# State-space mixer block followed by two gated MLPs with layer norms

A Trainium2 kernel in raw Bass, and a series of changes to it. Each change is traced through the code, then its result is given.

The kernel runs one sequence of 1024 tokens through an input projection, a causal convolution, a chunked state-space recurrence over 8 chunks, an output projection, and then two gated MLPs in four stages. SP loads weight pairs and down tiles into two slots each, ACT rounds them to a high part, DVE or Pool subtracts to get the low part, and PE multiplies high and low parts in three passes. The second half of the input projection is interleaved with the chunk loop at the places listed in `BETWEEN`. PSUM banks are shared by name between phases. Each engine runs its own program in order, and counted semaphores such as `phi`, `plo`, `dhi`, `dlo`, `tap_dve` and `dec_exp` order the engines against one another.

## The inputs

The reference program's inputs, by name, type and shape:

~~~text
L0_attn_hidden_states: float32 [1, 1024, 512]
L0_attn_w_in: float32 [1284, 512]
L0_attn_conv_w: float32 [768, 4]
L0_attn_conv_b: float32 [768]
L0_attn_A_log: float32 [4]
L0_attn_D: float32 [4]
L0_attn_dt_bias: float32 [4]
L0_attn_w_out: float32 [512, 512]
L0_attn_ln1_w: float32 [512]
L0_attn_ln2_w: float32 [512]
L0_attn_gate_w: float32 [1792, 512]
L0_attn_up_w: float32 [1792, 512]
L0_attn_down_w: float32 [512, 1792]
L0_ffn_W_gate: float32 [1376, 512]
L0_ffn_W_up: float32 [1376, 512]
L0_ffn_W_down: float32 [512, 1376]
~~~

## The kernel

This version passes the check below. Parts that the changes do not touch are left out, as marked.

~~~python
from contextlib import ExitStack
import numpy as np
import concourse.bass as bass
from concourse import mybir
F32 = mybir.dt.float32
F32R = mybir.dt.float32r
ALU = mybir.AluOpType
ACT = mybir.ActivationFunctionType
P = 128
L = 1024
DM = 512
KT = DM // P
H = 4
NCH = L // P
NHALF = 2
CPH = NCH // NHALF
HT = L // NHALF
TAPS = 4
HALO = TAPS - 1
CONV = 6
EPS = 1e-5
NEVER = -1e30
F_MLP, F_FFN = 1792, 1376
T_MLP = F_MLP // P
T_FFN = -(-F_FFN // P)
IN_TILES = [("dt", 0), ("conv", 1), ("conv", 0), ("conv", 2), ("conv", 3), ("conv", 4),
            ("conv", 5), ("z", 0), ("z", 1), ("z", 2), ("z", 3), ("pad", 0)]
IN_PAIRS = len(IN_TILES) // 2
STAGES = [(IN_PAIRS, H, T_MLP, 0), (IN_PAIRS, H, T_MLP, 1),
          (IN_PAIRS + T_MLP, H + T_MLP, T_FFN, 0), (IN_PAIRS + T_MLP, H + T_MLP, T_FFN, 1)]
BASE = [0, T_MLP, 2 * T_MLP, 2 * T_MLP + T_FFN]
STEPS = 2 * (T_MLP + T_FFN)
U0 = NHALF * IN_PAIRS
CONSTS = 5
SOFT_STEPS = 24
BETWEEN = {(-1, 4): 0, (0, 0): 1, (0, 1): 2, (1, 0): 3, (1, 1): 4, (1, 2): 5,
           (2, 0): 6, (2, 1): 7, (2, 2): 8, (2, 3): 9, (2, 4): 10}
CONV_ORDER = [j for kind, j in IN_TILES if kind == "conv"]
IN_COUNT = len(IN_TILES) - 1
ATANH = [1.0 / (2 * n + 1) for n in range(8)]
def build(nc, x, pairs, downs, conv_w, conv_b, a_log, d_skip, dt_bias, ln1, ln2, out):
    ctx = ExitStack()
    with ctx:
        def sb(name, shape, dt=F32):
            return ctx.enter_context(nc.sbuf_tensor(name, shape, dt))
        def sem(name):
            return ctx.enter_context(nc.semaphore(name))
# ... lines 48 to 50 left out
        zs = sb("zs", [P, NHALF, H, HT])
        cin = sb("cin", [P, CONV, HALO + HT])
        xbc = sb("xbc", [P, NHALF, CONV, HT])
        wo_hi = sb("wo_hi", [P, H, DM], F32R)
        wo_lo = sb("wo_lo", [P, H, DM], F32R)
# ... lines 56 to 73 left out
        neg_a = sb("neg_a", [P, H])
        cw = sb("cw", [P, CONV, TAPS])
        cb = sb("cb", [P, CONV])
        half_neg = sb("half_neg", [P, 1])
        minus_one = sb("minus_one", [P, 1])
# ... lines 79 to 108 left out
        bank = [ctx.enter_context(nc.psum_tensor(f"bank{i}", [P, DM], F32)) for i in range(8)]
        B_IN = bank[0:2]
        B_S, B_D, B_E, B_Y, B_ST, B_O = bank[2:8]
        B_ACC = bank[2:6]
        B_BX = bank[1]
        B_NT = [bank[6], bank[7]]
        def in_bank(half, i):
            return B_IN[0 if half else i % 2]
        def x_bank(c):
            return [B_E, B_O, B_Y, B_ST][c] if c < CPH else [B_E, B_O][c % 2]
        def heads(b):
            return b[:, :].rearrange("p (h q) -> p h q", h=H)
# ... lines 121 to 126 left out
        phi, plo, pair_used, dhi, dlo, down_used = map(
            sem, ("pair_hi_rdy", "pair_lo_rdy", "pair_used", "down_hi_rdy", "down_lo_rdy", "down_used"))
        xsq, hsq, ms_rdy, rms_rdy, xn_rdy, xt_ps, xt_hi, xt_lo = map(
            sem, ("xsq", "hsq", "ms_rdy", "rms_rdy", "xn_rdy", "xt_ps", "xt_hi", "xt_lo"))
        first_hi, first_lo = sem("first_tile_hi"), sem("first_tile_lo")
        in_ps, in_free = sem("in_ps"), sem("in_free")
# ... lines 133 to 149 left out
        def per_head(t):
            return t.rearrange("p (a h) -> p a h", a=1).to_broadcast([P, CPH, H])
        def wait(eng, s, value):
            if not isinstance(value, int) or value > 0:
                eng.wait_ge(s, value)
        block = ctx.enter_context(nc.Block())
        @block.sync
        def _(sp):
# ... lines 158 to 160 left out
            def load_down(v, tile, slot):
                wait(sp, dlo, v - 1)
                sp.dma_start(down_raw[:, slot, :], downs[tile]).then_inc(down_in[slot], 16)
            for c in range(CPH):
                sp.dma_start(resid[:, c, :], x[c]).then_inc(x_in[c], 16)
                if c == 0:
                    sp.dma_start(ln_b[:, :], ln1.to_broadcast([P, DM])).then_inc(ln1_in, 16)
            load_pair(0, 0, 0)
            load_pair(1, 1, 1)
            for dst, src in ((cw[:, :, :], conv_w), (cb[:, :], conv_b),
                             (dtb_b[:, :], dt_bias.to_broadcast([P, H])),
                             (neg_a[:, :], a_log.to_broadcast([P, H])),
                             (dskip_b[:, :], d_skip.to_broadcast([P, H]))):
                sp.dma_start(dst, src).then_inc(consts_in, 16)
            for c in range(CPH, NCH):
                sp.dma_start(resid[:, c, :], x[c]).then_inc(x_in[c], 16)
            load_down(0, 0, 0)
            load_down(1, 1, 1)
            for u in range(2, U0 + 2):
                load_pair(u, u % IN_PAIRS if u < U0 else IN_PAIRS + u - U0, u % 2)
                if u == 9:
                    sp.wait_ge(xn_rdy, NCH)
                    sp.dma_start(ln_b[:, :], ln2.to_broadcast([P, DM])).then_inc(ln2_in, 16)
                if u == 7:
                    load_down(2, 2, 0)
                    load_down(3, 3, 1)
            load_down(H, H, 0)
            for s, (p0, d0, n, half) in enumerate(STAGES):
                b = BASE[s]
                looped = (n - 2) // 2
                with sp.Fori(0, looped) as i:
                    for j in range(2):
                        load_pair(i * 2 + (U0 + b + j + 2), i * 2 + (p0 + j + 2), (b + j) % 2)
                        load_down(i * 2 + (H + b + j + 1), i * 2 + (d0 + j + 1), (b + j + 1) % 2)
                for k in range(2 * looped, n):
                    g = b + k
                    following = STAGES[s + 1] if s + 1 < len(STAGES) else None
                    if k + 2 < n:
                        load_pair(U0 + g + 2, p0 + k + 2, g % 2)
                    elif following:
                        load_pair(U0 + g + 2, following[0] + k + 2 - n, g % 2)
                    if k + 1 < n:
                        load_down(H + g + 1, d0 + k + 1, (g + 1) % 2)
                    elif following:
# ... lines 205 to 216 left out
        def _(pool):
# ... lines 218 to 235 left out
            def rms_of(which, n, squares, count):
                pool.wait_ge(squares, count)
                pool.tensor_scalar(rms[:, which, count - 1:count], ssq[:, which, count - 1:count],
                                   1.0 / DM, EPS, ALU.mult, ALU.add).then_inc(ms_rdy, 1)
                pool.wait_ge(ms_rdy, n + 1)
                pool.tensor_tensor(rms[:, which, count - 1:count], rms[:, which, count - 1:count],
                                   half_neg[:, :], ALU.pow).then_inc(rms_rdy, 1)
# ... lines 243 to 256 left out
            def softplus(half):
                done = [SOFT_STEPS * half]
                def step(instruction):
                    instruction.then_inc(soft, 1)
                    done[0] += 1
                    pool.wait_ge(soft, done[0])
                v, e, t, p = (dv[:, i, :, :] for i in range(4))
                dt, a = dt_c[:, half, :, :], a_c[:, :, :]
                pool.wait_ge(dt_exp, half + 1)
                step(pool.tensor_scalar(t, e, 2.0, None, ALU.add))
                step(pool.tensor_tensor(t, t, minus_one[:, :].rearrange("p (c h) -> p c h", c=1)
                                        .to_broadcast([P, CPH, H]), ALU.pow))
                step(pool.tensor_tensor(e, e, t, ALU.mult))
                step(pool.tensor_tensor(t, e, e, ALU.mult))
                step(pool.tensor_scalar(p, t, ATANH[-1], None, ALU.mult))
                for c in ATANH[-2:0:-1]:
                    step(pool.tensor_scalar(p, p, c, None, ALU.add))
                    step(pool.tensor_tensor(p, p, t, ALU.mult))
                step(pool.tensor_scalar(p, p, ATANH[0], 2.0, ALU.add, ALU.mult))
                step(pool.tensor_tensor(p, p, e, ALU.mult))
                step(pool.tensor_scalar(v, v, 0.0, None, ALU.max))
                step(pool.tensor_tensor(dt, p, v, ALU.add))
                pool.wait_ge(nega_rdy, 1)
                step(pool.tensor_tensor(a, dt, per_head(neg_a[:, :]), ALU.mult))
                step(pool.tensor_copy(a_hl[:, half, :, 0, :], a))
                step(pool.tensor_tensor(a_hl[:, half, :, 1, :], a, a_hl[:, half, :, 0, :].bitcast(F32), ALU.subtract))
                assert done[0] == SOFT_STEPS * (half + 1)
            def out_weight_lo(v):
                pool.wait_ge(dhi, v + 1)
                pool.tensor_tensor(wo_lo[:, v, :], down_raw[:, v % 2, :], wo_hi[:, v, :].bitcast(F32), ALU.subtract)\
                    .then_inc(dlo, 1)
            def tri_times_a(n):
                half, c = divmod(n, CPH)
                pool.wait_ge(soft, SOFT_STEPS * (half + 1))
                wait(pool, e_ps, n)
                pool.tensor_tensor(
                    r_hl[:, :, :, :].rearrange("p s h q -> p (s h) q"),
                    tri[:, :].rearrange("p (a q) -> p a q", a=1).to_broadcast([P, 2 * H, P]),
                    a_hl[:, half, c, :, :].bitcast(F32).rearrange("p s (h a) -> p (s h) a", a=1)
                        .to_broadcast([P, 2 * H, P]),
                    ALU.mult).then_inc(r_rdy, 1)
            def decays(n):
                half, c = divmod(n, CPH)
                pool.wait_ge(dec_exp, n + 1)
                wait(pool, xs_rdy, n - 1)
                pool.tensor_tensor(to_end[:, n % 2, :], decay[:, :, P - 1], dt_c[:, half, c, :], ALU.mult)\
                    .then_inc(end_rdy, 1)
                pool.wait_ge(car_exp, n + 1)
                wait(pool, y_ps, n)
                pool.tensor_tensor(ce[:, :, :], carry[:, :, :],
                                   xbc[:, half, 2:CONV, c * P:(c + 1) * P], ALU.mult).then_inc(ce_rdy, 1)
            softplus(0)
            tri_times_a(0)
            out_weight_lo(0)
            out_weight_lo(1)
            tri_times_a(1)
            decays(0)
            out_weight_lo(2)
            out_weight_lo(3)
            for it in range(NCH + 1):
                if it + 2 < NCH:
                    tri_times_a(it + 2)
                if it + 1 < NCH:
                    decays(it + 1)
                if it == 1:
                    softplus(1)
                if 1 <= it:
                    rms_of(1, NCH + it - 1, hsq, it)
                    pool.wait_ge(hid_rdy, it)
                    pool.tensor_tensor(resid[:, it - 1, :], resid[:, it - 1, :], hid[:, :], ALU.add)\
                        .then_inc(hx_rdy, 1)
            for s in range(len(STAGES)):
                for t in range(CPH):
                    n = s * CPH + t
                    pool.wait_ge(mv_rdy, n + 1)
                    pool.tensor_scalar(rstd[:, t:t + 1], mv[:, t, 1:2], EPS, None, ALU.add)\
                        .then_inc(ve_rdy, 1)
                    on_act = s == len(STAGES) - 1 and t < CPH - 1
                    if on_act:
                        pool.tensor_scalar(shift[:, t:t + 1], mv[:, t, 0:1], -1.0, None, ALU.mult)\
                            .then_inc(minus_mean, 1)
                    pool.wait_ge(ve_rdy, n + 1)
                    pool.tensor_tensor(rstd[:, t:t + 1], rstd[:, t:t + 1], half_neg[:, :], ALU.pow)\
                        .then_inc(rstd_rdy, 1)
                    if on_act:
                        pool.wait_ge(minus_mean, t + 1)
                        pool.wait_ge(rstd_rdy, n + 1)
                        pool.tensor_tensor(shift[:, t:t + 1], shift[:, t:t + 1], rstd[:, t:t + 1], ALU.mult)\
                            .then_inc(shift_rdy, 1)
        @block.tensor
        def _(pe):
            def three(dst, w_hi, w_lo, m_hi, m_lo, start, stop):
                pe.matmul(dst, w_hi, m_hi, start=start, stop=False)
                pe.matmul(dst, w_hi, m_lo, start=False, stop=False)
                return pe.matmul(dst, w_lo, m_hi, start=False, stop=stop)
            def transpose_chunk(dst, src, signal):
                for k in range(KT):
                    last = pe.transpose(dst[:, k * P:(k + 1) * P], src[:, k * P:(k + 1) * P], ident[:, :])
                last.then_inc(signal, 1)
            def x_t(c):
                pe.wait_ge(xn_rdy, c + 1)
                if c >= CPH:
                    wait(pe, xt_lo, c - 1 if c >= CPH + 2 else CPH)
                transpose_chunk(x_bank(c), normed[:, c % 2, :], xt_ps)
            def project(half, i):
                u, j = half * IN_PAIRS + i // 2, i % 2
                n = half * IN_COUNT + i
                if n == 0:
                    pe.wait_ge(first_lo, 1)
# ... lines 366 to 372 left out
            def dt_t(half):
                pe.wait_ge(in_free, half * IN_COUNT + 1)
                wait(pe, dec_exp, 2 * half)
                for c in range(CPH):
                    last = pe.transpose(B_D[:, c * P:(c + 1) * P], dt_row[:, c * P:(c + 1) * P], ident[:, :])
                last.then_inc(dtt_ps, 1)
            def bx_t(n):
                half, c = divmod(n, CPH)
                pe.wait_ge(conv_rdy, half * CONV + 2)
                if n == 0:
                    pe.wait_ge(in_free, IN_COUNT - 1)
                wait(pe, bx_rdy, n)
                for i, tile in enumerate((1, 0)):
# ... lines 386 to 388 left out
            def flat(t):
                return t.rearrange("p h q -> p (h q)")
            def scores(n):
# ... lines 392 to 409 left out
                last.then_inc(e_ps, 1)
                pe.wait_ge(conv_rdy, (half + 1) * CONV)
                wait(pe, att_mul, n)
                pe.matmul(B_S[:, :], xbc[:, half, 1, tok], xbc[:, half, 2:CONV, tok], start=True, stop=True)\
                    .then_inc(s_ps, 1)
            def mix(n):
# ... lines 416 to 441 left out
            def h2_t(n):
                pe.wait_ge(h2_rdy, n + 1)
                pe.wait_ge(st_rdy, min(n + 3, NCH - 1))
                wait(pe, h2t_lo, n)
                transpose_chunk(B_ST, normed[:, n % 2, :], h2t_ps)
# ... lines 447 to 452 left out
            pe.wait_ge(xt_lo, CPH)
            for i in range(IN_COUNT):
                project(0, i)
                if i == 1:
                    dt_t(0)
                if i % 2 and i < 8:
                    x_t(CPH + i // 2)
            bx_t(0)
# ... lines 461 to 481 left out
            def gate_up(i, c, half):
                pe.wait_ge(plo, i * 2 + (c + U0 + 1))
                for j, (freed, signal) in enumerate(((silu_rdy, gate_ps), (g_rdy, up_ps))):
                    if c == 0 and j == 0:
                        pe.wait_ge(in_free, NHALF * IN_COUNT)
                    elif c == 0:
                        pe.wait_ge(bx_rdy, NCH)
# ... lines 489 to 494 left out
            def down(i, c, start, stop):
                pe.wait_ge(dlo, i * 2 + (c + H + 1))
                pe.wait_ge(g_lo_s, i * 2 + (c + 1))
                for t in range(CPH):
                    tok = slice(t * P, (t + 1) * P)
                    last = three(B_ACC[t][:, :], g_hl[c % 2][:, 0, tok], g_hl[c % 2][:, 1, tok],
                                 down_hi[:, c % 2, :], down_lo[:, c % 2, :], start, stop)
                    if stop and t < CPH - 1:
                        last.then_inc(acc_ps, 1)
                last.then_inc(down_used, 1)
# ... lines 505 to 513 left out
            out_proj(NCH - 1)
            for s, (p0, d0, n, half) in enumerate(STAGES):
                b = BASE[s]
                gate_up(0, b + 1, half)
# ... lines 518 to 523 left out
                for part, (first, end) in enumerate(loops(s)):
                    with pe.Fori(first, end) as i:
                        for j in range(2):
                            gate_up(i, b + 2 + j, half)
                            down(i, b + 1 + j, False, False)
                    if s in (1, 2) and part < 2:
                        ln_t(s - 1, part)
                for k in range(2 * end + 2, n):
                    gate_up(0, b + k, half)
                    down(0, b + k - 1, False, False)
                if s + 1 < len(STAGES):
                    if s:
                        pe.wait_ge(lt_lo, CPH * s)
                    else:
                        pe.wait_ge(h2t_lo, NCH)
                    gate_up(0, b + n, STAGES[s + 1][3])
                down(0, b + n - 1, False, True)
        @block.scalar
        def _(act):
# ... lines 543 to 547 left out
            def split_down(i, c, dst):
                act.wait_ge(down_in[c % 2], i * 16 + 16 * (c // 2 + 1))
                act.activation(dst, down_raw[:, c % 2, :], ACT.Copy).then_inc(dhi, 1)
            def square(src, which, c, signal):
                wait(act, xsq, NCH * which)
                wait(act, signal, c)
                act.activation(junk[:, :], src, ACT.Square, accum_out=ssq[:, which, c:c + 1])\
                    .then_inc(signal, 1)
            def transposed_hi(ps, count, b, n, signal):
                half, c = divmod(n, CPH)
                act.wait_ge(ps, count)
                act.activation(act_hi[:, half, :, c * P:(c + 1) * P], heads(b), ACT.Copy).then_inc(signal, 1)
            def conv_silu(half, m):
                j = CONV_ORDER[m]
                act.wait_ge(tap_dve, HALO * (half * CONV + m + 1))
                act.activation(xbc[:, half, j, :], xbc[:, half, j, :], ACT.Silu).then_inc(conv_rdy, 1)
            def leave(half, i):
                n = half * IN_COUNT + i
                kind, j = IN_TILES[i]
                act.wait_ge(in_ps, n + 1)
                b = in_bank(half, i)
                if kind == "dt":
                    wait(act, dtt_ps, half)
                    act.activation(dt_row[:, :], b[:, :], ACT.Copy).then_inc(in_free, 1)
                elif kind == "conv":
                    if half:
                        act.wait_ge(tap_dve, HALO * i)
                        act.activation(cin[:, j, 0:HALO], cin[:, j, HT:HT + HALO], ACT.Copy)\
                            .then_inc(halo_rdy, 1)
                        act.wait_ge(halo_rdy, i)
                    act.activation(cin[:, j, HALO:HALO + HT], b[:, :], ACT.Copy).then_inc(cin_rdy, 1)
                    act.activation(xbc[:, half, j, :], b[:, :], ACT.Identity,
                                   scale=cw[:, j, HALO:TAPS], bias=cb[:, j:j + 1]).then_inc(in_free, 1)
                else:
                    act.activation(zs[:, half, j, :], b[:, :], ACT.Silu).then_inc(in_free, 1)
                if i % 2 or i == IN_COUNT - 1:
                    split_pair(0, half * IN_PAIRS + i // 2 + 2)
            def dt_exps(half):
                act.wait_ge(dt_sum, 2 * half + 2)
                act.activation(dv[:, 1, :, :], dv[:, 1, :, :], ACT.Exp).then_inc(dt_exp, 1)
            def exps(n):
                act.wait_ge(d_ps, n + 1)
                wait(act, att_mul, n)
                wait(act, end_rdy, n)
                act.activation(decay[:, :, :], heads(B_D), ACT.Exp).then_inc(dec_exp, 1)
                act.wait_ge(e_ps, n + 1)
                wait(act, ce_rdy, n)
                act.activation(carry[:, :, :], heads(B_E), ACT.Exp).then_inc(car_pre, 1)
                act.wait_ge(car_pre, n + 1)
                wait(act, st_rdy, n - 1)
                act.activation(carry_last[:, n % 2, :], carry[:, :, P - 1], ACT.Copy).then_inc(car_exp, 1)
            def bx_copy(n):
                act.wait_ge(bxt_ps, n + 1)
                wait(act, y_ps, n - 1)
                wait(act, st_ps, n - 1)
                act.activation(bx[:, n % 2, :, :], B_BX[:, 0:2 * P].rearrange("p (i q) -> p i q", i=2), ACT.Copy)\
                    .then_inc(bx_rdy, 1)
            def scale_x(n):
                act.wait_ge(bx_rdy, n + 1)
                act.wait_ge(end_rdy, n + 1)
                wait(act, st_ps, n - 1)
                for h in range(H):
                    last = act.activation(xs[:, n % 2, h, :], bx[:, n % 2, 1, :], ACT.Copy,
                                          scale=to_end[:, n % 2, h:h + 1])
                last.then_inc(xs_rdy, 1)
            def y_hi(n):
                act.wait_ge(y_rdy, n + 1)
                wait(act, o_ps, n - 1)
                act.activation(y_hl[:, n % 2, 0, :, :], y[:, :, :], ACT.Copy).then_inc(y_hi_s, 1)
            def leave_between(it, place):
                if (it, place) in BETWEEN:
                    leave(1, BETWEEN[it, place])
            def h2_hi(n):
                transposed_hi(h2t_ps, n + 1, B_ST, n, h2t_hi)
            def square_hid(n):
                act.wait_ge(hid_rdy, n + 1)
                square(hid[:, :], 1, n, hsq)
            for c in range(CPH):
                act.wait_ge(x_in[c], 16)
                square(resid[:, c, :], 0, c, xsq)
            for c in range(CPH):
                transposed_hi(xt_ps, c + 1, x_bank(c), c, xt_hi)
                if c == 0:
                    act.wait_ge(pair_in[0], 16)
                    act.activation(pair_hi[:, 0, 0, :, :], pair_raw[:, 0, 0, :, :], ACT.Copy).then_inc(first_hi, 1)
            act.activation(pair_hi[:, 0, 1, :, :], pair_raw[:, 0, 1, :, :], ACT.Copy).then_inc(phi, 1)
            split_pair(0, 1)
            act.wait_ge(consts_in, CONSTS * 16)
            act.activation(neg_a[:, :], neg_a[:, :], ACT.Exp).then_inc(aexp_rdy, 1)
            for c in range(CPH, NCH):
                act.wait_ge(x_in[c], 16)
                square(resid[:, c, :], 0, c, xsq)
            for i in range(IN_COUNT):
                leave(0, i)
                if i == 3:
                    dt_exps(0)
                if IN_TILES[i] in (("z", 0), ("z", 1), ("z", 2)):
                    for m in (2 * IN_TILES[i][1], 2 * IN_TILES[i][1] + 1):
                        conv_silu(0, m)
                if i in (8, 10):
                    for v in (i - 8, i - 7):
                        split_down(0, v, wo_hi[:, v, :])
                if i % 2 and i // 2 < CPH:
                    transposed_hi(xt_ps, CPH + i // 2 + 1, x_bank(CPH + i // 2), CPH + i // 2, xt_hi)
            exps(0)
            bx_copy(0)
            leave_between(-1, 4)
            scale_x(0)
            bx_copy(1)
            for it in range(NCH):
                if it + 1 < NCH:
                    exps(it + 1)
                leave_between(it, 0)
                if it + 1 < NCH - 1:
                    scale_x(it + 1)
                if it == 0:
                    dt_exps(1)
                if it == 2:
                    for m in range(CONV - 2):
                        conv_silu(1, m)
                leave_between(it, 1)
                if it == 2:
                    for m in range(CONV - 2, CONV):
                        conv_silu(1, m)
                y_hi(it)
                if it == 1:
                    square_hid(0)
                leave_between(it, 2)
                if it >= 2:
                    square_hid(it - 1)
                    h2_hi(it - 2)
                leave_between(it, 3)
                if it + 2 < NCH:
                    bx_copy(it + 2)
                leave_between(it, 4)
                if it == 4:
                    split_down(0, H, down_hi[:, 0, :])
            def gated_step(i, c):
                act.wait_ge(gate_ps, i * 2 + (c + 1))
                if c:
                    act.wait_ge(g_rdy, i * 2 + c)
                act.activation(gate_s, B_IN[0][:, :], ACT.Silu).then_inc(silu_rdy, 1)
                if c < STEPS - 2:
                    act.wait_ge(up_ps, i * 2 + (c + 1))
                    split_pair(i, c + U0 + 2)
                act.wait_ge(g_rdy, i * 2 + (c + 1))
                act.activation(g_hl[c % 2][:, 0, :], gated, ACT.Copy).then_inc(g_hi_s, 1)
                if c < STEPS - 1:
                    if c:
                        act.wait_ge(down_used, i * 2 + c)
                    split_down(i, c + H + 1, down_hi[:, (c + 1) % 2, :])
            def ln_hi(half, part):
                for t in (2 * part, 2 * part + 1):
                    n = half * CPH + t
                    transposed_hi(lt_ps, n + 1, B_NT[n % 2], n, lt_hi)
            for s, (p0, d0, n, half) in enumerate(STAGES):
                b = BASE[s]
                if s == 0:
# ... lines 706 to 708 left out
                if s == 0:
                    h2_hi(NCH - 2)
                    square_hid(NCH - 1)
                gated_step(0, b + 1)
                if s == 0:
                    h2_hi(NCH - 1)
                for part, (first, end) in enumerate(loops(s)):
                    with act.Fori(first, end) as i:
                        for j in range(2):
                            gated_step(i, b + 2 + j)
                    if s in (1, 2) and part < 2:
                        ln_hi(s - 1, part)
                for k in range(2 * end + 2, n):
# ... lines 722 to 727 left out
        def _(dve):
            def f32(t):
                return t.bitcast(F32)
            def pair_rest(i, c):
                dve.wait_ge(phi, i * 2 + (c + 1))
                dve.tensor_tensor(pair_lo[:, c % 2, :, :, :].rearrange("p j k f -> p (j k f)"),
                                  pair_raw[:, c % 2, :, :, :].rearrange("p j k f -> p (j k f)"),
                                  f32(pair_hi[:, c % 2, :, :, :].rearrange("p j k f -> p (j k f)")),
                                  ALU.subtract).then_inc(plo, 1)
            def down_rest(i, c, hi, lo):
                dve.wait_ge(dhi, i * 2 + (c + 1))
                dve.tensor_tensor(lo, down_raw[:, c % 2, :], f32(hi), ALU.subtract).then_inc(dlo, 1)
            def x_norm(c):
                dve.wait_ge(rms_rdy, c + 1)
                if c == 0:
                    dve.wait_ge(ln1_in, 16)
                wait(dve, xt_ps, c - 1)
                dve.scalar_tensor_tensor(out=normed[:, c % 2, :], in0=resid[:, c, :], scalar=rms[:, 0, c:c + 1],
                                         in1=ln_b[:, :], op0=ALU.mult, op1=ALU.mult).then_inc(xn_rdy, 1)
            def transposed_lo(hi_signal, count, b, n, signal):
                half, c = divmod(n, CPH)
                tok = slice(c * P, (c + 1) * P)
                dve.wait_ge(hi_signal, count)
                dve.tensor_tensor(act_lo[:, half, :, tok], heads(b), f32(act_hi[:, half, :, tok]), ALU.subtract)\
                    .then_inc(signal, 1)
            def taps(half, m):
                j = CONV_ORDER[m]
                dve.wait_ge(in_free, half * IN_COUNT + m + 2)
                if half == 0 and m == 0:
                    dve.wait_ge(zeroed, 8)
                for k in range(HALO):
                    wait(dve, tap_dve, HALO * (half * CONV + m) + k)
                    dve.scalar_tensor_tensor(out=xbc[:, half, j, :], in0=cin[:, j, k:k + HT],
                                             scalar=cw[:, j, k:k + 1], in1=xbc[:, half, j, :],
                                             op0=ALU.mult, op1=ALU.add).then_inc(tap_dve, 1)
            def dt_bias_sum(half):
                dve.wait_ge(dtt_ps, half + 1)
                if half == 0:
                    dve.wait_ge(consts_in, CONSTS * 16)
                wait(dve, soft, SOFT_STEPS * half)
                v, e = dv[:, 0, :, :], dv[:, 1, :, :]
                dve.tensor_tensor(v, heads(B_D)[:, :, 0:H], per_head(dtb_b[:, :]), ALU.add).then_inc(dt_sum, 1)
                dve.wait_ge(dt_sum, 2 * half + 1)
                dve.scalar_tensor_tensor(out=e, in0=v, scalar=-1.0, in1=v, op0=ALU.mult, op1=ALU.min)\
                    .then_inc(dt_sum, 1)
            def attention(n):
                half, c = divmod(n, CPH)
                dve.wait_ge(s_ps, n + 1)
                dve.wait_ge(dec_exp, n + 1)
                if c == 0:
                    dve.wait_ge(soft, SOFT_STEPS * (half + 1))
                wait(dve, y_ps, n - 1)
                for h in range(H):
                    last = dve.scalar_tensor_tensor(out=att[:, n % 2, h, :], in0=B_S[:, h * P:(h + 1) * P],
                                                    scalar=dt_c[:, half, c, h:h + 1], in1=decay[:, h, :],
                                                    op0=ALU.mult, op1=ALU.mult)
                last.then_inc(att_mul, 1)
                dve.wait_ge(att_mul, n + 1)
                if n == 0:
                    dve.wait_ge(diag_rdy, 1)
                dve.tensor_tensor(att[:, n % 2, :, :], att[:, n % 2, :, :], dskip_diag[:, :, :], ALU.add)\
                    .then_inc(att_d, 1)
            def y_gate(n):
                half, c = divmod(n, CPH)
                dve.wait_ge(in_free, (half + 1) * IN_COUNT)
                dve.wait_ge(y_ps, n + 1)
                wait(dve, y_lo_s, n)
                dve.tensor_tensor(y[:, :, :], heads(B_Y), zs[:, half, :, c * P:(c + 1) * P], ALU.mult)\
                    .then_inc(y_rdy, 1)
            def y_rest(n):
                dve.wait_ge(y_hi_s, n + 1)
                dve.tensor_tensor(y_hl[:, n % 2, 1, :, :], y[:, :, :], f32(y_hl[:, n % 2, 0, :, :]), ALU.subtract)\
                    .then_inc(y_lo_s, 1)
            def update_state(n):
                dve.wait_ge(st_ps, n + 1)
                dve.wait_ge(car_exp, n + 1)
                wait(dve, st_rdy, n)
                for h in range(H):
                    last = dve.scalar_tensor_tensor(out=state[:, h, :], in0=state[:, h, :],
                                                    scalar=carry_last[:, n % 2, h:h + 1],
                                                    in1=B_ST[:, h * P:(h + 1) * P], op0=ALU.mult, op1=ALU.add)
                last.then_inc(st_rdy, 1)
            def hidden(n):
                dve.wait_ge(o_ps, n + 1)
                wait(dve, hx_rdy, n)
                wait(dve, hsq, n)
                wait(dve, h2_rdy, n)
                dve.tensor_tensor(hid[:, :], B_O[:, :], resid[:, n, :], ALU.add).then_inc(hid_rdy, 1)
            def h2_norm(n):
                dve.wait_ge(rms_rdy, NCH + n + 1)
                dve.wait_ge(ln2_in, 16)
                wait(dve, h2t_ps, n - 1)
                if n < 2:
                    dve.wait_ge(xt_ps, NCH)
                dve.scalar_tensor_tensor(out=normed[:, n % 2, :], in0=hid[:, :], scalar=rms[:, 1, n:n + 1],
                                         in1=ln_b[:, :], op0=ALU.mult, op1=ALU.mult).then_inc(h2_rdy, 1)
            def h2_lo(n):
                transposed_lo(h2t_hi, n + 1, B_ST, n, h2t_lo)
            def tiles_rest(it, place):
                i = BETWEEN.get((it, place), 0)
                if i % 2 or i == IN_COUNT - 1:
                    pair_rest(0, IN_PAIRS + i // 2 + 2)
            for c in range(CPH):
                x_norm(c)
            for c in range(CPH):
                transposed_lo(xt_hi, c + 1, x_bank(c), c, xt_lo)
            dve.wait_ge(plo, 1)
            pair_rest(0, 1)
            x_norm(CPH)
            x_norm(CPH + 1)
            dve.wait_ge(masks, 4)
            dve.tensor_copy(strict[:, :], strict_f[:, :]).then_inc(ones_rdy, 1)
            dve.tensor_copy(ident_r[:, :], ident[:, :]).then_inc(ones_rdy, 1)
            dve.tensor_scalar(ones[:, :], strict_f[:, :], 0.0, 1.0, ALU.mult, ALU.add).then_inc(ones_rdy, 1)
            dve.tensor_copy(never[:, :, :], never_f[:, :].rearrange("p (a q) -> p a q", a=1)
                            .to_broadcast([P, H, P])).then_inc(ones_rdy, 1)
            dve.wait_ge(aexp_rdy, 1)
            dve.tensor_scalar(neg_a[:, :], neg_a[:, :], -1.0, None, ALU.mult).then_inc(nega_rdy, 1)
            dve.wait_ge(nega_rdy, 1)
            for p in range(IN_PAIRS):
                if p == 0:
                    dt_bias_sum(0)
                if p >= 2:
                    pair_rest(0, p + 2)
                if 0 <= 2 * p - 1 < CONV:
                    taps(0, 2 * p - 1)
                if p < 2:
                    pair_rest(0, p + 2)
                if 2 * p < CONV:
                    taps(0, 2 * p)
                if p < CPH:
                    transposed_lo(xt_hi, CPH + p + 1, x_bank(CPH + p), CPH + p, xt_lo)
                if p < 2:
                    x_norm(CPH + p + 2)
            attention(0)
            for it in range(NCH):
                if it >= 2:
                    h2_norm(it - 2)
                if it == 2:
                    taps(1, 4)
                if it + 1 < NCH:
                    attention(it + 1)
                if it == 0:
                    taps(1, 0)
                    dt_bias_sum(1)
                elif it == 1:
                    taps(1, 2)
                elif it == 2:
                    taps(1, 5)
                tiles_rest(it, 0)
                y_gate(it)
                if it + 1 < NCH:
                    update_state(it)
                y_rest(it)
                if it == 1:
                    taps(1, 3)
                if it == 0:
                    taps(1, 1)
                if it >= 1:
                    hidden(it - 1)
                tiles_rest(it, 1)
                tiles_rest(it, 2)
                if it >= 2:
                    h2_lo(it - 2)
                tiles_rest(it, 3)
                tiles_rest(it, 4)
                if it == 4:
                    down_rest(0, H, down_hi[:, 0, :], down_lo[:, 0, :])
            def gated_step(i, c):
                dve.wait_ge(silu_rdy, i * 2 + (c + 1))
                dve.wait_ge(up_ps, i * 2 + (c + 1))
                if c:
                    dve.wait_ge(g_lo_s, i * 2 + c)
                dve.tensor_tensor(gated, B_IN[1][:, :], gate_s, ALU.mult).then_inc(g_rdy, 1)
                if c < STEPS - 2:
                    pair_rest(i, c + U0 + 2)
                dve.wait_ge(g_hi_s, i * 2 + (c + 1))
                dve.tensor_tensor(g_hl[c % 2][:, 1, :], gated, f32(g_hl[c % 2][:, 0, :]), ALU.subtract)\
                    .then_inc(g_lo_s, 1)
                if c < STEPS - 1:
                    down_rest(i, c + H + 1, down_hi[:, (c + 1) % 2, :], down_lo[:, (c + 1) % 2, :])
            def join(s, t):
                n = STAGES[s][3] * CPH + t
                if t < CPH - 1:
                    dve.wait_ge(acc_ps, s * (CPH - 1) + t + 1)
                else:
                    dve.wait_ge(down_used, BASE[s] + STAGES[s][2])
                dve.wait_ge(hx_rdy, NCH)
                dve.tensor_tensor(resid[:, n, :], B_ACC[t][:, :], resid[:, n, :], ALU.add).then_inc(acc_free, 1)
            def moments(s, t):
                count = s * CPH + t + 1
                dve.wait_ge(acc_free, count)
                dve.bn_stats(bn[:, t, :], resid[:, STAGES[s][3] * CPH + t, :]).then_inc(bn_rdy, 1)
                dve.wait_ge(bn_rdy, count)
                dve.bn_aggr(mv[:, t, :], bn[:, t, :]).then_inc(mv_rdy, 1)
            def ln_apply(s, t):
                n = STAGES[s][3] * CPH + t
                dve.wait_ge(rstd_rdy, s * CPH + t + 1)
                dve.tensor_scalar(resid[:, n, :], resid[:, n, :], mv[:, t, 0:1], rstd[:, t:t + 1],
                                  ALU.subtract, ALU.mult).then_inc(ln_rdy, 1)
# ... lines 928 to 931 left out
            h2_norm(NCH - 2)
            for s, (p0, d0, n, half) in enumerate(STAGES):
                b = BASE[s]
                gated_step(0, b)
# ... lines 936 to 943 left out
                    h2_norm(NCH - 1)
                gated_step(0, b + 1)
                if s:
                    for t in range(CPH):
                        ln_apply(s - 1, t)
                else:
                    h2_lo(NCH - 1)
                for part, (first, end) in enumerate(loops(s)):
                    with dve.Fori(first, end) as i:
                        for j in range(2):
                            gated_step(i, b + 2 + j)
                    if s in (1, 2) and part < 2:
                        ln_lo(s - 1, part)
                for k in range(2 * end + 2, n):
                    gated_step(0, b + k)
            join(s, 0)
            for t in range(CPH):
                if t + 1 < CPH:
                    join(s, t + 1)
                moments(s, t)
            ln_apply(s, CPH - 1)
def loops(s):
    pairs = (STAGES[s][2] - 2) // 2 - (s == len(STAGES) - 1)
    cuts = [0, pairs // 3, 2 * (pairs // 3), pairs] if s in (1, 2) else [0, pairs]
    return list(zip(cuts, cuts[1:]))
def _feature_tiles(w, tiles):
    padded = np.zeros((tiles * P, DM), w.dtype)
    padded[:w.shape[0]] = w
    return padded.reshape(tiles, P, KT, P).transpose(0, 3, 2, 1)
def _down_tiles(w, tiles):
    padded = np.zeros((tiles * P, DM), w.dtype)
    padded[:w.shape[1]] = w.T
    return padded.reshape(tiles, P, DM)
def kernel(**inputs):
    import concourse.bacc as bacc
    from concourse.bass_utils import run_bass_kernel_spmd
    a = {k[3:]: np.asarray(v) for k, v in inputs.items()}
    w_in = _feature_tiles(a["attn_w_in"], 11)
    row = {"z": 0, "conv": H, "dt": 10}
    blank = np.zeros_like(w_in[0])
    firsts = [blank if kind == "pad" else w_in[row[kind] + j] for kind, j in IN_TILES]
    projections = np.stack(firsts).reshape(IN_PAIRS, 2, P, KT, P)
    mlp = np.stack([_feature_tiles(a[f"attn_{n}_w"], T_MLP) for n in ("gate", "up")], axis=1)
    ffn = np.stack([_feature_tiles(a[f"ffn_W_{n}"], T_FFN) for n in ("gate", "up")], axis=1)
    arrays = {
        "x": a["attn_hidden_states"].reshape(NCH, P, DM),
        "pairs": np.concatenate([projections, mlp, ffn]).transpose(0, 2, 1, 3, 4),
        "downs": np.concatenate([_down_tiles(a["attn_w_out"], H), _down_tiles(a["attn_down_w"], T_MLP),
                                 _down_tiles(a["ffn_W_down"], T_FFN)]),
        "conv_w": a["attn_conv_w"].reshape(CONV, P, TAPS).transpose(1, 0, 2),
        "conv_b": a["attn_conv_b"].reshape(CONV, P).T,
        "a_log": a["attn_A_log"].reshape(1, H),
        "d_skip": a["attn_D"].reshape(1, H),
# ... lines 997 to 1002 left out
    args = [nc.dram_tensor(k, v.shape, F32, kind="ExternalInput").ap() for k, v in arrays.items()]
    out = nc.dram_tensor("out", (NCH, P, DM), F32, kind="ExternalOutput").ap()
# ... lines 1005 to 1008 left out
~~~

## The check

Each version is built for the chip and then run in the instruction-level simulator with its race detector on. The run must end, and the outputs must be finite and agree with the reference within bounds. A version can fail by a data race (a PSUM bank conflict among them), a semaphore race, a deadlock, NaN or inf, wrong values, a read of memory that it has not written, or a refusal by the build. The simulator fills memory that was never written with NaN and refuses most reads of bytes that still belong to an earlier tile.

## Change 1, to the kernel above

~~~diff
--- before.py
+++ after.py
@@ -879,18 +879,16 @@
                 if it + 1 < NCH:
                     update_state(it)
                 y_rest(it)
-                if it == 1:
-                    taps(1, 3)
+                tiles_rest(it, 1)
                 if it == 0:
                     taps(1, 1)
                 if it >= 1:
                     hidden(it - 1)
-                tiles_rest(it, 1)
-                tiles_rest(it, 2)
                 if it >= 2:
                     h2_lo(it - 2)
-                tiles_rest(it, 3)
-                tiles_rest(it, 4)
+                if it == 1:
+                    taps(1, 3)
+                tiles_rest(it, 2)
                 if it == 4:
                     down_rest(0, H, down_hi[:, 0, :], down_lo[:, 0, :])
             def gated_step(i, c):
@@ -961,7 +959,6 @@
                 if t + 1 < CPH:
                     join(s, t + 1)
                 moments(s, t)
-            ln_apply(s, CPH - 1)
 def loops(s):
     pairs = (STAGES[s][2] - 2) // 2 - (s == len(STAGES) - 1)
     cuts = [0, pairs // 3, 2 * (pairs // 3), pairs] if s in (1, 2) else [0, pairs]
~~~

The change reorders tiles_rest, taps(1, 3), hidden and h2_lo in the DVE loop, drops the tiles_rest calls for places 3 and 4, and removes the final ln_apply(s, CPH - 1). Two things are to be checked: whether every pair tile still gets its pair_rest and plo increment, and whether the last chunk of resid is normalised and ln_rdy reaches every value waited for.

`tiles_rest` calls `pair_rest(0, IN_PAIRS + i // 2 + 2)` for odd `i` and for `i` = 10. `BETWEEN` puts `i` = 1, 3, 5, 7, 9, 10 at (0,0), (1,0), (1,2), (2,1), (2,3), (2,4), which are pairs 8 to 13. Only places 0, 1 and 2 are still called, so pairs 12 and 13 get no `pair_rest`. `plo` stands at 12: one for pair 0, seven for pairs 1 to 7, four for pairs 8 to 11.

`gate_up` with `c` = 0 waits for `plo` 0 + 12 + 1 = 13. DVE's next `pair_rest` is inside `gated_step(0, b)`, behind `silu_rdy` 1 and `up_ps` 1. ACT posts `silu_rdy` only after `gate_ps` 1, and `gate_ps` comes from that same `gate_up`. PE, ACT and DVE wait on each other in a closed circle.

The removed `ln_apply(s, CPH - 1)` ran with `s` = 3 on `resid[:, 7, :]` and gave DVE's thirteenth `ln_rdy`, after twelve from `ln_apply(s - 1, t)`. That chunk would stay unnormalised, a second fault. The circle closes at the first step of stage 0, before that line's place is reached.

Verdict: it deadlocks.

Result: the version deadlocked.

~~~text
DeadlockException: Deadlock detected!
simulate(): machine quiescent with 18 timeline(s) still parked — deadlock:
  core 0 I-1433: parked on SemWait { wait: SyncWait { sync_type: semaphore, id: 122, ant_name: Some("pair_lo_rdy"), wait_mode: sem_ge_imm, wait_value: Some(13), wait_reg: None }, receive_overhead_ns: 12 }
  core 0 I-3200: parked on SemWait { wait: SyncWait { sync_type: semaphore, id: 175, ant_name: Some("gate_ps"), wait_mode: sem_ge_imm, wait_value: Some(1), wait_reg: None }, receive_overhead_ns: 8 }
  core 0 I-3202: parked on DeviceAcquire { device: Engine { engine: Activation, component: WAIT_STAGE }, role: OTHER, parts: DeviceParts { mask: 65535, mode: 0 } }
[cut]
~~~

## Change 2, to the kernel above

This one passes the check and is taken as given; a later change starts from it.

~~~diff
--- before.py
+++ after.py
@@ -181,7 +181,7 @@
                 if u == 9:
                     sp.wait_ge(xn_rdy, NCH)
                     sp.dma_start(ln_b[:, :], ln2.to_broadcast([P, DM])).then_inc(ln2_in, 16)
-                if u == 7:
+                if u == 6:
                     load_down(2, 2, 0)
                     load_down(3, 3, 1)
             load_down(H, H, 0)
@@ -307,18 +307,16 @@
                                    xbc[:, half, 2:CONV, c * P:(c + 1) * P], ALU.mult).then_inc(ce_rdy, 1)
             softplus(0)
             tri_times_a(0)
-            out_weight_lo(0)
-            out_weight_lo(1)
+            for v in range(H):
+                out_weight_lo(v)
             tri_times_a(1)
             decays(0)
-            out_weight_lo(2)
-            out_weight_lo(3)
             for it in range(NCH + 1):
                 if it + 2 < NCH:
                     tri_times_a(it + 2)
                 if it + 1 < NCH:
                     decays(it + 1)
-                if it == 1:
+                if it == 0:
                     softplus(1)
                 if 1 <= it:
                     rms_of(1, NCH + it - 1, hsq, it)
@@ -637,20 +635,23 @@
             for c in range(CPH, NCH):
                 act.wait_ge(x_in[c], 16)
                 square(resid[:, c, :], 0, c, xsq)
-            for i in range(IN_COUNT):
-                leave(0, i)
-                if i == 3:
+            for p in range(IN_PAIRS):
+                for i in range(2 * p, min(2 * p + 2, IN_COUNT)):
+                    leave(0, i)
+                if p == 1:
                     dt_exps(0)
-                if IN_TILES[i] in (("z", 0), ("z", 1), ("z", 2)):
-                    for m in (2 * IN_TILES[i][1], 2 * IN_TILES[i][1] + 1):
+                if p == 3:
+                    for m in range(CONV - 1):
                         conv_silu(0, m)
-                if i in (8, 10):
-                    for v in (i - 8, i - 7):
+                if p == 4:
+                    conv_silu(0, CONV - 1)
+                if p in (3, 4):
+                    for v in (2 * p - 6, 2 * p - 5):
                         split_down(0, v, wo_hi[:, v, :])
-                if i % 2 and i // 2 < CPH:
-                    transposed_hi(xt_ps, CPH + i // 2 + 1, x_bank(CPH + i // 2), CPH + i // 2, xt_hi)
+                if p < CPH:
+                    transposed_hi(xt_ps, CPH + p + 1, x_bank(CPH + p), CPH + p, xt_hi)
+            bx_copy(0)
             exps(0)
-            bx_copy(0)
             leave_between(-1, 4)
             scale_x(0)
             bx_copy(1)
@@ -670,11 +671,10 @@
                     for m in range(CONV - 2, CONV):
                         conv_silu(1, m)
                 y_hi(it)
-                if it == 1:
-                    square_hid(0)
+                if it >= 1:
+                    square_hid(it - 1)
                 leave_between(it, 2)
                 if it >= 2:
-                    square_hid(it - 1)
                     h2_hi(it - 2)
                 leave_between(it, 3)
                 if it + 2 < NCH:
@@ -827,9 +827,11 @@
                 i = BETWEEN.get((it, place), 0)
                 if i % 2 or i == IN_COUNT - 1:
                     pair_rest(0, IN_PAIRS + i // 2 + 2)
+            x_norm(0)
+            x_norm(1)
             for c in range(CPH):
-                x_norm(c)
-            for c in range(CPH):
+                if c + 2 < CPH:
+                    x_norm(c + 2)
                 transposed_lo(xt_hi, c + 1, x_bank(c), c, xt_lo)
             dve.wait_ge(plo, 1)
             pair_rest(0, 1)
@@ -847,12 +849,9 @@
             for p in range(IN_PAIRS):
                 if p == 0:
                     dt_bias_sum(0)
-                if p >= 2:
-                    pair_rest(0, p + 2)
                 if 0 <= 2 * p - 1 < CONV:
                     taps(0, 2 * p - 1)
-                if p < 2:
-                    pair_rest(0, p + 2)
+                pair_rest(0, p + 2)
                 if 2 * p < CONV:
                     taps(0, 2 * p)
                 if p < CPH:
@@ -879,16 +878,16 @@
                 if it + 1 < NCH:
                     update_state(it)
                 y_rest(it)
-                if it == 1:
-                    taps(1, 3)
+                tiles_rest(it, 1)
                 if it == 0:
                     taps(1, 1)
                 if it >= 1:
                     hidden(it - 1)
-                tiles_rest(it, 1)
                 tiles_rest(it, 2)
                 if it >= 2:
                     h2_lo(it - 2)
+                if it == 1:
+                    taps(1, 3)
                 tiles_rest(it, 3)
                 tiles_rest(it, 4)
                 if it == 4:
~~~

## Change 3, on top of change 2

~~~diff
--- before.py
+++ after.py
@@ -859,11 +859,10 @@
                 if p < 2:
                     x_norm(CPH + p + 2)
             attention(0)
+            tiles_rest(-1, 2)
             for it in range(NCH):
                 if it >= 2:
                     h2_norm(it - 2)
-                if it == 2:
-                    taps(1, 4)
                 if it + 1 < NCH:
                     attention(it + 1)
                 if it == 0:
@@ -872,6 +871,7 @@
                 elif it == 1:
                     taps(1, 2)
                 elif it == 2:
+                    taps(1, 4)
                     taps(1, 5)
                 tiles_rest(it, 0)
                 y_gate(it)
~~~

The change adds a tiles_rest(-1, 2) call after attention(0) and moves taps(1, 4) from before attention(3) to just before taps(1, 5). Two things are to be checked: whether attention(3) can finish while the tap_dve increments of taps(1, 4) are still outstanding, and whether the added tiles_rest call leaves pair_rest running once per pair, in order, with phi and plo counts matching.

`taps(1, 4)` raises `tap_dve` from 30 to 33. Outside DVE, 33 is awaited by `conv_silu(1, 4)`, while `leave` asks for at most `HALO * 6` = 18. `conv_silu(1, 4)` sits in ACT's `it == 2` step after `exps(3)`, and the Trainium skill's PSUM page gives ScalarE a strict FIFO queue.

`attention(3)` needs `s_ps` 4, `dec_exp` 4 and `y_ps` 2. `dec_exp` 4 is the first activation of `exps(3)`. The `s_ps` matmul of `scores(3)` follows its `e_ps` and waits for `conv_rdy` 6, all first-half tiles, and `att_mul` 3 from `attention(2)`. `exps(3)` also waits for `ce_rdy` 3, which `decays(2)` posts after `y_ps` 2. All three lie ahead of `conv_silu(1, 4)`, so `attention(3)` finishes with 31 to 33 still outstanding.

`BETWEEN.get((-1, 2), 0)` returns 0, which is neither odd nor 10, so the added call issues nothing. The other calls still give pairs 8, 9, 10, 11, 12, 13 in that order. `plo` goes from 8 to 14, each step behind `phi` at `c + 1`.

Verdict: it passes the check.

Result: the version passed the check.

## Change 4, to the kernel above

~~~diff
--- before.py
+++ after.py
@@ -860,11 +860,10 @@
                 if p < 2:
                     x_norm(CPH + p + 2)
             attention(0)
+            tiles_rest(-1, 2)
             for it in range(NCH):
                 if it >= 2:
                     h2_norm(it - 2)
-                if it == 2:
-                    taps(1, 4)
                 if it + 1 < NCH:
                     attention(it + 1)
                 if it == 0:
@@ -873,6 +872,7 @@
                 elif it == 1:
                     taps(1, 2)
                 elif it == 2:
+                    taps(1, 4)
                     taps(1, 5)
                 tiles_rest(it, 0)
                 y_gate(it)
~~~

The change calls tiles_rest(-1, 2) once before the DVE loop and, at it == 2, issues taps(1, 4) after attention(3) instead of before it. Two things are to be checked: whether the lookup of (-1, 2) in BETWEEN leaves the sequence of pair_rest calls and plo increments correct, and whether s_ps, dec_exp and y_ps reach the values attention(3) needs before taps(1, 4) runs.

`BETWEEN` has the key (-1, 4) but not (-1, 2), so the lookup gives its default 0. `tiles_rest` acts for `i % 2` or `i == IN_COUNT - 1`, and 0 meets neither. Before the loop `plo` counts pairs 0 to 7, which is 8. The calls at (0,0), (1,0), (1,2), (2,1), (2,3) and (2,4) then add pairs 8 to 13, each once. `plo` reaches 14, above the 13 of the first `gate_up`.

`attention(3)` waits for `s_ps` 4, `dec_exp` 4 and `y_ps` 2. ACT issues `exps(3)` at the head of `it == 2`. `exps(3)` takes `att_mul` 3 from `attention(2)` and both `end_rdy` 3 and `ce_rdy` 3 from `decays(2)`, which has itself waited for `y_ps` 2. The `s_ps` matmul in `scores(3)` asks for `conv_rdy` 6 and `att_mul` 3.

ACT's reader of `taps(1, 4)` is `conv_silu(1, 4)` at `tap_dve` 33, behind `exps(3)` on the same queue. None of the three counts passes through it. `taps(1, 4)` then finds `in_free` 17 from `leave(1, 5)`, and `taps(1, 5)` still follows it at 33.

Verdict: it passes the check.

Result: the version passed the check.
